# A change to a kernel

A Trainium2 kernel in raw Bass. Each change is traced through the code before it is run; then its result is given, and at the end why.

## The inputs

From the reference program:

~~~python
kernel_name = 'mk_lm_tower_d2_tok_ids2048_r4_48239a'
~~~

The reference program's inputs, by name, type and shape:

~~~text
x: int32 [8, 256]
L0_tok_Wq: float32 [4, 512, 128]
L0_tok_Wk: float32 [4, 512, 128]
L0_attn_Wr: float32 [2048, 512]
L0_attn_Wk: float32 [2048, 512]
L0_attn_Wv: float32 [2048, 512]
L0_attn_Wo: float32 [512, 2048]
L0_attn_time_decay: float32 [16, 128]
L0_attn_time_first: float32 [16, 128]
L0_attn_time_mix_k: float32 [1, 1, 512]
L0_attn_time_mix_v: float32 [1, 1, 512]
L0_attn_time_mix_r: float32 [1, 1, 512]
L0_ffn_w1: float32 [2048, 512]
L0_ffn_b1: float32 [2048]
L0_ffn_w2: float32 [512, 2048]
L0_ffn_b2: float32 [512]
L1_attn_Wq: float32 [512, 2048]
L1_attn_Wk: float32 [512, 2048]
L1_attn_Wv: float32 [512, 2048]
L1_attn_Wo: float32 [2048, 512]
L1_ffn_lut: float32 [16]
L1_ffn_gate_idx: int32 [1376, 512]
L1_ffn_up_idx: int32 [1376, 512]
L1_ffn_down_idx: int32 [512, 1376]
~~~

## The kernel

This version passes the check below. Parts that the changes do not touch are left out, as marked.

~~~python
from contextlib import ExitStack
import concourse.bass as bass
from concourse import mybir
ALU = mybir.AluOpType
ACT = mybir.ActivationFunctionType
AX = mybir.AxisListType
F32 = mybir.dt.float32
F16 = mybir.dt.float16
BF16 = mybir.dt.bfloat16
I32 = mybir.dt.int32
I16 = mybir.dt.int16
P = 128
B, S, D = 8, 256, 512
KT = D // P
NTOK = B * S
NT = NTOK // P
CH = 512
NC = NTOK // CH
TPC = CH // P
LAYERS = 4
HEADS = 16
FF = 2048
GLU = 1376
PW = 2048
# ... lines 25 to 29 left out
M_GROUPS = HEADS // 4
# ... lines 31 to 54 left out
def build(nc, a):
    with ExitStack() as ctx:
        def sb(name, shape, dt):
            return ctx.enter_context(nc.sbuf_tensor(name, shape, dt))
        def sem(name):
            return ctx.enter_context(nc.semaphore(name))
# ... lines 61 to 70 left out
        stat = sb("stat", [P, TPC, 6], F32)
# ... lines 72 to 80 left out
        ps = ctx.enter_context(nc.psum_tensor("ps", [P, 8, 512], F32))
# ... lines 82 to 89 left out
        tokT = [act_T(0), act_T(1)]
# ... lines 91 to 100 left out
        stg_full = [sem(f"stg_full{i}") for i in range(2)]
        consts_in, rest_in, b2_in = (sem(x) for x in (
            "consts_in", "rest_in", "b2_in"))
        w_ready, tw_hi, pet_in = (sem(x) for x in (
            "w_ready", "tw_hi", "pet_in"))
        setup_done, abs_done, wsum_ps, scale_done, b2_added = (sem(x) for x in (
            "setup_done", "abs_done", "wsum_ps", "scale_done", "b2_added"))
        dve_chain, act_chain, pool_chain, dec_chain = (sem(x) for x in (
            "dve_chain", "act_chain", "pool_chain", "dec_chain"))
        enc32, enc_hi, enc_lo, row32, row_hi, row_lo = (sem(x) for x in (
            "enc32", "enc_hi", "enc_lo", "row32", "row_hi", "row_lo"))
        ew_ps, ew_hi, ew_lo, p1_hi, p1_lo = (sem(x) for x in (
            "ew_ps", "ew_hi", "ew_lo", "p1_hi", "p1_lo"))
        pt_ps, pt_hi, pt_lo, pr_ps, pr_hi, pr_lo = (sem(x) for x in (
            "pt_ps", "pt_hi", "pt_lo", "pr_ps", "pr_hi", "pr_lo"))
        q_ps, k_ps, q_hi, k_hi, q_split, k_split = (sem(x) for x in (
            "q_ps", "k_ps", "q_hi", "k_hi", "q_split", "k_split"))
        scored, masked, row_max, exps, inv_sum, probs = (sem(x) for x in (
            "scored", "masked", "row_max", "exps", "inv_sum", "probs"))
        pT_ps, pT_hi, pT_split = (sem(x) for x in (
            "pT_ps", "pT_hi", "pT_split"))
        to_ps, to_free = (sem(x) for x in (
            "to_ps", "to_free"))
        ln_stat, ln_rstd, ln_x_ready, ln_T, ln_hi, ln_done = (sem(x) for x in (
            "ln_stat", "ln_rstd", "ln_x_ready", "ln_T", "ln_hi", "ln_done"))
        mix_tmp, mix_y, mix_hi, mix_lo = (sem(x) for x in (
            "mix_tmp", "mix_y", "mix_hi", "mix_lo"))
        r_ps, k2_ps, v_ps = (sem(x) for x in (
            "r_ps", "k2_ps", "v_ps"))
        r_sb, k_sb, kv_sb, scan_done, s_sb, o32_sb, o_hi, o_lo = (sem(x) for x in (
            "r_sb", "k_sb", "kv_sb", "scan_done", "s_sb", "o32_sb", "o_hi", "o_lo"))
        rw_hi, rw_lo, rw_out, rw_acc = (sem(x) for x in (
            "rw_hi", "rw_lo", "rw_out", "rw_acc"))
        rw_stored = [sem(f"rw_stored{i}") for i in range(2)]
        rw32_in = [sem(f"rw32_in{i}") for i in range(2)]
        rw_in = [sem(f"rw_in{i}") for i in range(4)]
        wo_ps, wo_acc = (sem(x) for x in (
            "wo_ps", "wo_acc"))
        idx_in, dec_out = (sem(x) for x in (
            "idx_in", "dec_out"))
        gidx_in, gdec_mask, gdec_leaf, gdec_done = (sem(x) for x in (
# ... lines 142 to 149 stand in the diff
            "ga_ps", "up_ps", "silu_sb", "prod_sb", "gl_hi", "gl_lo"))
        out_sem, tick = (sem(x) for x in (
            "out_sem", "tick"))
        te, ve, se, ge = nc.tensor, nc.vector, nc.scalar, nc.gpsimd
# ... lines 154 to 156 left out
        def weight_slot(stage, g):
            if stage == "ffn":
                return wa[:, g * 4096:g * 4096 + 4096]
            b_slot = planes[:, 2:4, :].rearrange("p a b -> p (a b)")
            return b_slot if g % 2 == 0 else wa[:, :]
        def halves(slot, piece, n=PW):
            at = piece * 2 * PW
            return [slot[:, at:at + n], slot[:, at + PW:at + PW + n]]
        def pe_project(u, bank, done, w, x, between=None):
            for kt in range(KT):
                if kt == 1 and between is not None:
                    between()
                for n, (i, j) in enumerate(PASSES):
                    mm = te.matmul(ps[:, bank, :], w(i, kt), x(j, kt), start=(kt == 0 and n == 0),
                                   stop=(kt == KT - 1 and n == 2))
            mm.then_inc(done, 1)
        def pe_scores(pe, u):
            pe.wait_ge(q_split, u + 1)
            pe.wait_ge(k_split, u + 1)
            for b in range(2):
# ... lines 177 to 181 left out
                for n, (i, j) in enumerate(PASSES):
                    mm = te.matmul(second, qs[i][:, t0 + P:t0 + S], ks[j][:, t0:t0 + S], start=(n == 0), stop=(n == 2))
            mm.then_inc(scored, 1)
        def pe_transpose_probs(pe, u):
            pe.wait_ge(probs, u + 1)
            for b in range(2):
                for i in range(3):
                    at = b * 384 + i * P
                    mm = te.transpose(ps[:, 4 + b, i * P:i * P + P], prob[:, at:at + P], ident[:, :])
            mm.then_inc(pT_ps, 1)
        def act_q(act, u):
            act.wait_ge(q_ps, u + 1)
            se.activation(qs[0], ps[:, 0, :], ACT.Copy, scale=SCALE).then_inc(q_hi, 1)
        def act_k(act, u):
            act.wait_ge(k_ps, u + 1)
            se.activation(ks[0], ps[:, 1, :], ACT.Copy).then_inc(k_hi, 1)
        def dve_q(dve, u):
            dve.wait_ge(q_hi, u + 1)
            ve.scalar_tensor_tensor(qs[1], ps[:, 0, :], SCALE, qs[0], ALU.mult, ALU.subtract).then_inc(q_split, 1)
        def dve_k(dve, u):
            dve.wait_ge(k_hi, u + 1)
            ve.tensor_tensor(ks[1], ps[:, 1, :], ks[0], ALU.subtract).then_inc(k_split, 1)
        def dve_max(dve, u):
            dve.wait_ge(scored, u + 1)
            mask = causal.rearrange("p (b k) -> p b k", b=1).to_broadcast([P, 2, P])
            for x in (ps[:, 2, 0:S].rearrange("p (b k) -> p b k", b=2), ps[:, 3, :].rearrange("p (b k) -> p b k", b=2)[:, :, P:S]):
                ins = ve.tensor_tensor(x, x, mask, ALU.add)
            ins.then_inc(masked, 1)
            dve.wait_ge(masked, u + 1)
            ve.tensor_reduce(nmax[:, 0:2], ps[:, 2, 0:S].rearrange("p (b k) -> p b k", b=2), AX.X, ALU.max, negate=True)
            ve.tensor_reduce(nmax[:, 2:4], ps[:, 3, :].rearrange("p (b k) -> p b k", b=2), AX.X, ALU.max, negate=True).then_inc(row_max, 1)
# ... lines 213 to 231 left out
        def act_pT(act, u):
            act.wait_ge(pT_ps, u + 1)
            se.activation(pT[0].rearrange("p (b k) -> p b k", b=2), pT_view, ACT.Copy).then_inc(pT_hi, 1)
        def dve_pT(dve, u):
            dve.wait_ge(pT_hi, u + 1)
            ve.tensor_tensor(pT[1].rearrange("p (b k) -> p b k", b=2), pT_view,
                             pT[0].rearrange("p (b k) -> p b k", b=2), ALU.subtract).then_inc(pT_split, 1)
# ... lines 239 to 245 left out
        TOK_W = wa[:, 8192:16384].rearrange("p (i l q k d) -> p i l q k d", i=2, l=LAYERS, q=2, k=KT)
# ... lines 247 to 264 left out
        def tok_project(pe, u):
# ... lines 266 to 277 left out
            for q, done in ((0, q_ps), (1, k_ps)):
                for b in range(2):
# ... lines 280 to 282 left out
                    for n, (i, j) in enumerate(PASSES):
                        mm = te.matmul(ps[:, q, b * S + P:b * S + S], ew_tile(l, i, c * TPC + 2 * b + 1)[:, q * P:q * P + P],
                                       p_cols(j, c, b)[:, S:384], start=False, stop=(n == 2))
                mm.then_inc(done, 1)
        def tok_ew(pe, u, b):
            l, c = TOK[u]
            k = nth(l, c, (0, 1, 2)) - 1
            if b == 0:
# ... lines 291 to 294 left out
                if u > LN_UNIT:
                    pe.wait_ge(ln_done, TPC)
# ... lines 297 to 300 left out
            for z in range(2):
                tt = c * TPC + 2 * b + z
                for kt in range(KT):
                    for n, (i, j) in enumerate(PASSES):
                        mm = te.matmul(ps[:, 6 + b, z * S:z * S + S].rearrange("p (q d) -> p q d", q=2),
                                       tokT[j][:, kt, tt * P:tt * P + P], TOK_W[:, i, l + 1, :, kt, :],
                                       start=(kt == 0 and n == 0), stop=(kt == KT - 1 and n == 2))
            mm.then_inc(ew_ps, 1)
        def tok_pt(pe, u):
# ... lines 310 to 315 left out
            for b in range(2):
# ... lines 317 to 321 left out
                for n, (x, y) in enumerate(PASSES):
                    mm = te.matmul(at[:, S:384], p_rows(x, c, b)[:, S:384], pT[y][:, t0 + S:t0 + 384], start=(n == 0), stop=(n == 2))
            mm.then_inc(pt_ps, 1)
        def tok_pr(pe, u):
            l, c = TOK[u]
            for b in range(2):
# ... lines 328 to 333 left out
                for n, (x, y) in enumerate(PASSES):
                    mm = te.matmul(at[:, 0:P], pT[y][:, t0:t0 + P], p_rows(x, c, b)[:, 0:P], start=(n == 0), stop=(n == 2))
            mm.then_inc(pr_ps, 1)
        TOK_OUT = [1, 3, 0, 2]
        def tok_out(pe, c):
            u = OUT_AT[c]
            if c == 0:
                pe.wait_ge(row_lo, NT)
            if c > 1:
                pe.wait_ge(ln_done, TPC)
# ... lines 344 to 346 left out
            for n, i in enumerate(TOK_OUT):
# ... lines 348 to 352 left out
                for z, (kk, at) in enumerate(terms):
                    for m, (x, y) in enumerate(PASSES):
                        mm = te.matmul(ps[:, 6 + n % 2, :], p_cols(y, c, b)[:, at:at + P], encR(x, kk),
                                       start=(z == 0 and m == 0), stop=(z == len(terms) - 1 and m == 2))
                mm.then_inc(to_ps, 1)
        def ln_x(e):
            if 4 <= e < 16:
                return middle(*((0, 2), (0, 3), (1, 0), (1, 1))[e % 4]).rearrange("p (k t) -> p k t", k=2)
            if e < 44:
                x = planes[:, (0 if e < 4 else 4) + e % 4 // 2, :].bitcast(F32).rearrange("p (k t) -> p k t", k=KT)
                at = (CH if e < 4 else 0) // 2
# ... lines 364 to 372 stand in the diff
        def ln_dve_chunk(dve, f, c, chain):
# ... lines 374 to 379 stand in the diff
            ve.tensor_scalar(rstd[:, c * TPC:c * TPC + TPC], mv[:, c * TPC:c * TPC + TPC, 1], EPS, None, ALU.add).then_inc(ln_stat, 1)
        def ln_pool_chunk(pool, f, c):
            pool.wait_ge(ln_stat, 4 * f + c + 1)
            r = rstd[:, c * TPC:c * TPC + TPC]
            ge.tensor_tensor(r, r, half[:, :], ALU.pow).then_inc(ln_rstd, 1)
        def ln_dve_x(dve, f, c, j):
            e = 16 * f + 4 * c + j
            tt = c * TPC + j
            if j == 0:
                dve.wait_ge(ln_rstd, 4 * f + c + 1)
            if e >= 4:
                dve.wait_ge(ln_T, e - 3)
            ve.tensor_scalar(ln_x(e), h[:, tt, :].rearrange("p (k t) -> p k t", k=2), mv[:, tt, 0:1], rstd[:, tt:tt + 1], ALU.subtract,
                             ALU.mult).then_inc(ln_x_ready, 1)
# ... lines 394 to 401 stand in the diff
        def ln_act(act, f, c, j):
            e = 16 * f + 4 * c + j
            tt = c * TPC + j
            act.wait_ge(ln_T, e + 1)
            src = ln_bank(e).rearrange("p (k t) -> p k t", k=KT)
            se.activation(tokT[0][:, :, tt * P:tt * P + P], src, ACT.Copy).then_inc(ln_hi, 1)
        def ln_dve_lo(dve, f, c, j):
            e = 16 * f + 4 * c + j
            tt = c * TPC + j
            dve.wait_ge(ln_hi, e + 1 - 16)
            src = ln_bank(e).rearrange("p (k t) -> p k t", k=KT)
            ve.tensor_tensor(tokT[1][:, :, tt * P:tt * P + P], src, tokT[0][:, :, tt * P:tt * P + P],
                             ALU.subtract).then_inc(ln_done, 1)
        def ln_chunk(eng, part, f, c):
            for j in range(TPC):
                part(eng, f, c, j)
        def last_pair(eng, p, pairs):
            return eng.If(p > pairs - 2)
        def first_pair(eng, p):
            return eng.If(p < 1)
        O_GL = 0
        def out_tile(pe, n, bank, pairs):
            pe.wait_ge(wo_acc, n + 1)
            for m, (x, y) in enumerate(pairs):
                mm = te.matmul(ps[:, bank, :], x, y, start=(m == 0), stop=(m == len(pairs) - 1))
            mm.then_inc(wo_ps, 1)
        def accumulate(dve, n, bank, tt):
            dve.wait_ge(wo_ps, n + 5)
            ve.tensor_tensor(h[:, tt, :], ps[:, bank, :], h[:, tt, :], ALU.add).then_inc(wo_acc, 1)
# ... lines 431 to 475 left out
        MO_PAIRS = M_GROUPS // 2
# ... lines 477 to 491 left out
        def rw_pe_proj(pe, c, n):
# ... lines 493 to 498 left out
            for what, done, free in ((0, r_ps, r_sb), (1, k2_ps, k_sb), (2, v_ps, kv_sb)):
                if t > 0:
                    pe.wait_ge(free, t)
                for kt in range(KT):
                    for z, (i, j) in enumerate(PASSES):
                        mm = te.matmul(ps[:, what, :], rw_w(q, what, i, kt, m), mix[what][j][:, kt, at:at + CH],
                                       start=(kt == 0 and z == 0), stop=(kt == KT - 1 and z == 2))
                mm.then_inc(done, 1)
        def rw_pe_out(pe, c, n):
# ... lines 508 to 511 left out
            for j in range(TPC):
                for z, (x, y) in enumerate(PASSES):
                    mm = te.matmul(ps[:, 4 + j, :], oT[t % 4][x][:, j * P:j * P + P], rw_wo(q, y, m),
                                   start=(n == 0 and z == 0), stop=(n == HEADS - 1 and z == 2))
            mm.then_inc(rw_out, 1)
# ... lines 517 to 526 left out
        def rw_act(act, c, n):
# ... lines 528 to 531 left out
            se.activation(r_buf, ps[:, 0, :], ACT.Sigmoid).then_inc(r_sb, 1)
# ... lines 533 to 535 left out
            se.activation(k_buf, ps[:, 1, :], ACT.Copy).then_inc(k_sb, 1)
# ... lines 537 to 539 left out
            se.activation(oT[t % 4][0], o_buf, ACT.Copy).then_inc(o_hi, 1)
# ... lines 541 to 571 left out
        def rw_dve_lo(dve, t):
            dve.wait_ge(o_hi, t + 1)
            ve.tensor_tensor(oT[t % 4][1], o_buf, oT[t % 4][0], ALU.subtract).then_inc(o_lo, 1)
        def rw_dve_acc(dve, c):
            dve.wait_ge(rw_out, HEADS * (c + 1))
            for j in range(TPC):
# ... lines 578 to 585 stand in the diff
            i = 0
            for c in range(NC):
                for n in range(HEADS):
# ... lines 589 to 591 left out
                    if c < NC - 1:
                        if n == 2:
                            ln_dve_chunk(dve, 0, c + 1, chain)
                        if n == 3:
                            ln_chunk(dve, ln_dve_x, 0, c + 1)
                        if 8 <= n < 8 + KT:
                            mix_dve(dve, c + 1, n - 8)
                    if (c, n) in LN_FF:
                        f1 = LN_FF.index((c, n))
                        dve.wait_ge(rw_acc, TPC * (f1 + 1))
                        ln_dve_chunk(dve, 1, f1, chain)
                    if c == NC - 1:
                        if n >= 4:
                            ln_dve_lo(dve, 1, (n - 4) // TPC, (n - 4) % TPC)
# ... lines 606 to 683 left out
        def gdec_pool_split(pool, b):
# ... lines 685 to 690 left out
            ge.tensor_tensor(lo, x, hi, ALU.subtract).then_inc(gfree, 1)
        def split(pool, k, before, dst, nth, n=PW):
# ... lines 693 to 697 left out
            for x in range(0, n, CH):
                ins = ge.tensor_tensor(dst[1][:, x:x + CH], stg[:, k, x:x + CH], dst[0][:, x:x + CH], ALU.subtract)
            ins.then_inc(w_ready, 1)
        f32_buf = [w32(i * 512, 512) for i in range(2)]
        NF = NC * HEADS
        FF_LAG, FF_BUF = 4, 6
        gT = [[w16(1024 + (n * 2 + i) * 256, 512) for i in range(2)] for n in range(FF_BUF)]
        magic = 1.5 * 2.0 ** 23
        def ff_pe_proj(pe, t):
            c, k = t // HEADS, t % HEADS
            g, m = k // 4, k % 4
            slot = weight_slot("ffn", g)
            if c == 0 and m == 0:
                pe.wait_ge(w_ready, WR_FF + 2 * g + 1)
            if k == 0:
                pe.wait_ge(ln_done, 16 + 4 * (c + 1))
            if t < 3:
                pe.wait_ge((r_sb, k_sb, kv_sb)[t], NC * HEADS)
            else:
                pe.wait_ge(g32, t - 2)
            for kt in range(KT):
                at = kt * CH + m * P
                for x in range(2):
                    mm = te.matmul(ps[:, t % 3, :], slot[:, at:at + P], tokT[x][:, kt, c * CH:c * CH + CH],
                                   start=(kt == 0 and x == 0), stop=(kt == KT - 1 and x == 1))
            mm.then_inc(h_ps, 1)
        def ff_pe_out(pe, t):
            c, k = t // HEADS, t % HEADS
            g, m = k // 4, k % 4
            slot = weight_slot("ffn", g)
            if c == 0 and m == 0:
# ... lines 729 to 741 stand in the diff
            if t == 0:
                act.wait_ge(o_lo, NC * HEADS)
            elif t > 1:
                act.wait_ge(g_lo, t - 1)
            se.activation(f32_buf[t % 2], ps[:, t % 3, :], ACT.Gelu, bias=par[:, C_B1 + t % HEADS:C_B1 + t % HEADS + 1]).then_inc(g32, 1)
            act.wait_ge(g32, t + 1)
            if t >= FF_BUF:
                act.wait_ge(ff_out, t - FF_BUF + 1)
            se.activation(gT[t % FF_BUF][0], f32_buf[t % 2], ACT.Copy).then_inc(g_hi, 1)
        def ff_dve(dve, t):
# ... lines 752 to 760 stand in the diff
            if tt == 0:
                dve.wait_ge(b2_in, 16)
            x = h[:, tt, :].rearrange("p (k t) -> p k t", k=2)
            ve.tensor_tensor(x, x, b2row, ALU.add).then_inc(b2_added, 1)
        def ff_ln(t):
            c, k = t // HEADS, t % HEADS
# ... lines 767 to 769 left out
        def ff_pe(pe):
            for t in range(NF):
                ff_pe_proj(pe, t)
                if t < 2:
                    rw_pe_out(pe, NC - 1, HEADS - 2 + t)
                if t >= FF_LAG:
                    ff_pe_out(pe, t - FF_LAG)
                if ff_ln(t):
                    ln_pe(pe, *ff_ln(t))
            ff_pe_out(pe, NF - FF_LAG)
            pe.wait_ge(g32, NF)
# ... lines 781 to 787 stand in the diff
                ff_act(act, t)
                if ff_ln(t):
                    ln_act(act, *ff_ln(t))
        def ff_dve_all(dve, chain):
            i = DEC_BLOCKS - len(FF_DEC)
            for t in range(NF):
                c, k = t // HEADS, t % HEADS
# ... lines 795 to 797 left out
                if c > 0 and k == FF_LAG - 1:
                    ff_dve_acc(dve, c - 1)
                if k == 4:
# ... lines 801 to 803 left out
                    else:
                        dve.wait_ge(ff_acc, TPC * c)
                    ln_dve_chunk(dve, f, x, chain)
# ... lines 807 to 832 left out
        MU = LAYERS * NC
        vT = [[planes[:, 4, (q * 2 + i) * 2048:(q * 2 + i) * 2048 + 2048].rearrange("p (t d) -> p t d", t=TPC) for i in range(2)] for q in range(2)]
        oH = [[[planes[:, 5, ((q * 4 + j) * 2 + i) * 512:((q * 4 + j) * 2 + i) * 512 + 512] for i in range(2)] for j in range(4)] for q in range(2)]
        VB, OB, FB = 7, 6, 7
        def mo_u(p, s, j):
            return p * 32 + MU + 4 * s + j
        def mo_q(pe, p, s, j, which, between=None):
            g, c = s // 4, s % 4
            slot = weight_slot("moba", g)
            u = mo_u(p, s, j)
# ... lines 843 to 860 stand in the diff
            pe.wait_ge(mo_lo, p * 32 + 4 * s)
            pe.wait_ge(mw_acc, p * 32 + 4 * s + tt + 4)
            q = (s - 1) % 2
            pairs = [(oH[q][j][x][:, tt * P:tt * P + P], halves(prev_slot, 3)[y][:, j * D:j * D + D]) for j in range(4) for x, y in PASSES]
# ... lines 865 to 871 stand in the diff
                pe.wait_ge(mo_lo, n)
                pe.wait_ge(mw_acc, n + 4)
            pairs = [(oH[1][j][x][:, tt * P:tt * P + P], halves(slot, 3)[y][:, j * D:j * D + D]) for j in range(4) for x, y in PASSES]
            for z, (x, y) in enumerate(pairs):
                mm = te.matmul(ps[:, TAIL_BANK[tt], :], x, y, start=(z == 0), stop=(z == len(pairs) - 1))
            mm.then_inc(mw_ps, 1)
        def mo_pv(pe, p, s, j):
            u = mo_u(p, s, j)
            pe.wait_ge(pT_split, u + 1)
            for b in range(2):
                for z, (x, y) in enumerate(PASSES):
                    te.matmul(ps[:, OB, b * S:b * S + S], vT[s % 2][x][:, 2 * b, j * P:j * P + P], pT[y][:, b * 384:b * 384 + S],
                              start=(z == 0), stop=False)
                for z, (x, y) in enumerate(PASSES):
                    mm = te.matmul(ps[:, OB, b * S + P:b * S + S], vT[s % 2][x][:, 2 * b + 1, j * P:j * P + P],
                                   pT[y][:, b * 384 + S:b * 384 + 384], start=False, stop=(z == 2))
            mm.then_inc(mo_ps, 1)
        def mo_rounds(eng, body):
            with eng.Fori(0, MO_PAIRS) as p:
                for s in range(8):
                    nstep = (p, s + 1) if s < 7 else (p + 1, 0)
                    cond = None if s < 7 else p < MO_PAIRS - 1
                    for j in range(4):
                        nround = (p, s, j + 1) if j < 3 else (*nstep, 0)
# ... lines 896 to 913 stand in the diff
                    pe.wait_ge(mv_lo, p * 32 + 4 * (s + 1) + j + 1)
                else:
# ... lines 916 to 927 stand in the diff
                act_q(act, mo_u(*nround))
            with Maybe(act, scond):
                mo_act_v(act, *nstep, j)
            act_pT(act, u)
            with Maybe(act, rcond):
                act_k(act, mo_u(*nround))
# ... lines 934 to 951 stand in the diff
                mo_dve_v(dve, *nstep, j)
            dve_pT(dve, u)
            with Maybe(dve, rcond):
                dve_k(dve, mo_u(*nround))
            n = p * 32 + 4 * s + j
            dve.wait_ge(mo_hi, n + 1)
# ... lines 958 to 966 stand in the diff
        sg_buf = [w32(i * 512, 512) for i in range(2)]
        hT = [[[w16(1024 + ((q * 4 + m) * 2 + i) * 256, 512) for i in range(2)] for m in range(4)] for q in range(2)]
        def glu_halves(g, piece):
            if g < 2:
                return halves(weight_slot("glu", g), piece)
            if piece == 2:
                return [stg[:, 0, i * 1024:i * 1024 + 1024].bitcast(F16) for i in range(2)]
            slot = weight_slot("glu", 1 - piece)
            return [slot[:, 6 * PW + i * PW:7 * PW + i * PW] for i in range(2)]
        def gl_rows(g, m):
            return G_LAST if g == 2 and m == 2 else P
        def gl_pe_proj(pe, t):
# ... lines 979 to 981 left out
            elif c == 0:
                pe.wait_ge(gfree, GDEC_BLOCKS)
            for m in range(G_TILES[g]):
# ... lines 985 to 990 stand in the diff
                    for kt in range(KT):
                        for z, (i, j) in enumerate(PASSES):
                            at = kt * W + m * P
                            mm = te.matmul(ps[:, bank, :], glu_halves(g, piece)[i][:, at:at + P],
# ... lines 995 to 1000 stand in the diff
            for j in range(TPC):
                pairs = []
                for m in range(G_TILES[g]):
                    r = gl_rows(g, m)
                    pairs += [(hT[t % 2][m][x][0:r, j * P:j * P + P], glu_halves(g, 2)[y][0:r, m * D:m * D + D]) for x, y in PASSES]
                out_tile(pe, O_GL + 4 * t + j, 6 + j % 2, pairs)
        def gl_act(act, t):
            g, c = GL_T[t]
            for m in range(G_TILES[g]):
# ... lines 1010 to 1013 left out
                se.activation(sg_buf[n % 2], ps[:, 2 * (n % 2), :], ACT.Silu).then_inc(silu_sb, 1)
                act.wait_ge(prod_sb, n + 1)
# ... lines 1016 to 1021 stand in the diff
                n = gl_base(t) + m
                dve.wait_ge(silu_sb, n + 1)
                dve.wait_ge(up_ps, n + 1)
# ... lines 1025 to 1030 stand in the diff
            act.wait_ge(ln_T, e + 1)
            if c < 2 and j == 0:
                act.wait_ge(setup_done, c + 1)
# ... lines 1034 to 1037 left out
            se.activation(x_buf(c)[:, :, b, at:at + P], src, ACT.Copy).then_inc(ln_done, 1)
# ... lines 1039 to 1041 left out
        def mix_dve(dve, c, kt):
            def lo(x):
                dve.wait_ge(mix_hi, x + 1)
                ve.tensor_tensor(mix_dst(x, 1), mix_out(x), mix_dst(x, 0), ALU.subtract).then_inc(mix_lo, 1)
            q, x = 4 * c + kt, x_buf(c)
            if kt == 0:
                dve.wait_ge(ln_done, 4 * c + 4)
            if q >= 2:
                dve.wait_ge(mix_y, 3 * (q - 1))
            ve.tensor_tensor(mix_t(c, q % 2), x[:, kt, :, 1:257], x[:, kt, :, 0:256], ALU.subtract).then_inc(mix_tmp, 1)
# ... lines 1052 to 1062 left out
        def mix_act(act, c, kt):
            for e in range(12 * c + 3 * kt, 12 * c + 3 * kt + 3):
                act.wait_ge(mix_y, e + 1)
                se.activation(mix_dst(e, 0), mix_out(e), ACT.Copy).then_inc(mix_hi, 1)
        def rw_split_act(act, j):
            act.wait_ge(rw_stored[j % 2], 16 * (j // 2 + 1))
            for x in range(2):
                act.wait_ge(rw32_in[x], 16 * (j + 1))
                at = j % 2 * 2 * PW + x * RW_HALF
                se.activation(wa[:, at:at + RW_HALF], stg[:, 0, x * RW_HALF:x * RW_HALF + RW_HALF], ACT.Copy).then_inc(rw_hi, 1)
        def rw_split_pool(pool, j):
            at = j % 2 * 2 * PW
            for z in range(2):
                pool.wait_ge(rw_hi, 2 * j + z + 1)
                for x in range(z * RW_HALF, z * RW_HALF + RW_HALF, CH):
                    ins = ge.tensor_tensor(wa[:, at + PW + x:at + PW + x + CH], stg[:, 0, x:x + CH], wa[:, at + x:at + x + CH], ALU.subtract)
# ... lines 1079 to 1084 left out
        def tok_pe(pe):
            pe.wait_ge(w_ready, 1)
            for kt in range(KT):
                pe.wait_ge(enc_lo, kt + 1)
                for q, done in ((0, q_ps), (1, k_ps)):
                    for n, (i, j) in enumerate(PASSES):
                        mm = te.matmul(ps[:, q, :], TOK_W[:, i, 0, q, kt, :], tokT[j][:, kt, 0:CH], start=(kt == 0 and n == 0),
                                       stop=(kt == KT - 1 and n == 2))
                    if kt == KT - 1:
                        mm.then_inc(done, 1)
# ... lines 1095 to 1124 left out
        def tok_act_out(act, c):
            for n, i in enumerate(TOK_OUT):
                act.wait_ge(to_ps, TPC * c + n + 1)
                se.activation(h[:, c * TPC + i, :], ps[:, 6 + n % 2, :], ACT.Copy).then_inc(to_free, 1)
# ... lines 1129 to 1310 left out
        def _(sp):
# ... lines 1312 to 1349 left out
            def load_rw(q):
                if q < 2:
                    if q == 0:
                        sp.wait_ge(ew_ps, 2 * (MU - NC))
# ... lines 1354 to 1360 left out
                elif q == 3:
                    sp.wait_ge(to_ps, NT)
# ... lines 1363 to 1409 left out
            sp.wait_ge(rw_out, HEADS * NC)
# ... lines 1411 to 1432 left out
            for i in range(6):
                n = (G_WIDTH if i % 3 < 2 else D_WIDTH)[i // 3]
                if i == 5:
                    sp.wait_ge(mo_ps, MO_PAIRS * 32)
                    sp.wait_ge(mw_ps, 8 + MO_PAIRS * 32)
                    sp.dma_start(gdec_idx, a["glu_idx"][:, GDEC_AT:G_COLS]).then_inc(gidx_in, 16)
# ... lines 1439 to 1448 stand in the diff
                pool.wait_ge(tw_hi, i + 1)
                for x in range(0, 1024, CH):
                    ins = ge.tensor_tensor(tok_w_dst(i, 1)[:, x:x + CH], stg[:, i % 2, x:x + CH], tok_w_dst(i, 0)[:, x:x + CH], ALU.subtract)
                ins.then_inc(w_ready, 1)
            for u in range(MU):
                for r in ROWS_AT.get(u, ()):
                    pool.wait_ge(row_hi, r + 1)
                    ge.tensor_tensor(encR(1, r), tok_tmp[r % 4], encR(0, r), ALU.subtract).then_inc(row_lo, 1)
# ... lines 1457 to 1459 left out
            def ffn_piece(g, k):
                dst = weight_slot("ffn", g)[:, k * PW:k * PW + PW]
                ternary(pool, k, P_FF[k] + g, k, dst, 2 * g + k)
            def slot_free(slot):
                last = max(q for q in range(RW_UNITS) if RW_SLOT[q] == slot)
# ... lines 1465 to 1483 left out
            pool.wait_ge(rw_out, HEADS * NC)
# ... lines 1485 to 1489 left out
            pool.wait_ge(ff_out, NF)
# ... lines 1491 to 1494 left out
            def gl_w(g):
                for k in range(3):
                    i = 3 * g + k
                    n = (G_WIDTH if k < 2 else D_WIDTH)[g]
                    split(pool, i % 2, P_GL[i % 2] + i // 2, halves(weight_slot("glu", g), k, n), PC_MO + 16 + i, n)
# ... lines 1500 to 1507 left out
        def _(act):
            tok_act(act)
            se.activation(wtmp[:, :], par[:, C_DECAY:C_DECAY + HEADS], ACT.Exp).then_inc(act_chain, 1)
            act.wait_ge(act_chain, 1)
            se.activation(wdec[:, :], wtmp[:, :], ACT.Exp, scale=-1.0).then_inc(act_chain, 1)
            rw_act_all(act)
            ff_act_all(act)
# ... lines 1515 to 1531 stand in the diff
            def chain(ins):
                k[0] += 1
                ins.then_inc(dve_chain, 1)
                dve.wait_ge(dve_chain, k[0])
            ve.memset(ones, 1.0)
            ve.memset(wsum[:, :], 0.0).then_inc(wo_ps, 4)
            ve.memset(half[:, :], -0.5).then_inc(wo_acc, 2)
# ... lines 1539 to 1541 left out
            ve.memset(stat[:, :, :], 0.0).then_inc(dec_chain, 1)
            ve.memset(mv[:, :, :], 0.0).then_inc(mw_ps, 8)
            ve.memset(rstd[:, :], 0.0).then_inc(mw_acc, 8)
            def setup():
# ... lines 1546 to 1549 left out
                chain(ve.tensor_copy(tok_rows, tok_rows_i))
            dve.wait_ge(consts_in, 48)
            tok_dve(dve, chain, setup)
            dve.wait_ge(wsum_ps, 1)
            chain(ve.tensor_reduce(wsc[:, 0:2], ps[:, 7, 0:8].rearrange("p (w g) -> p w g", w=2), AX.X, ALU.add))
            chain(ve.tensor_scalar(wsc[:, 2:4], wsc[:, 0:2], 1.0 / (FF * D), 1e-8, ALU.mult, ALU.max))
            ve.reciprocal(wsc[:, 4:6], wsc[:, 2:4]).then_inc(scale_done, 1)
            dve.wait_ge(to_free, NT)
# ... lines 1558 to 1563 left out
            dve.wait_ge(act_chain, 2)
            rw_dve_all(dve, chain)
            rw_dve_lo(dve, HEADS * NC - 1)
# ... lines 1567 to 1596 stand in the diff
                    if at in (0, 2, 4):
                        gdec_dve_mask(dve, b)
                    if at in (0, 2, 5):
                        gdec_dve_leaves(dve, b)
                    if at in (1, 3, 6):
# ... lines 1602 to 1611 stand in the diff
                    gdec_step(t, 4 + j)
            for j in range(TPC):
                accumulate(dve, O_GL + 44 + j, 6 + j % 2, 12 + j)
        @block.tensor
        def _(pe):
            tok_pe(pe)
            pe.wait_ge(abs_done, 2 * F_GROUPS)
            pe.wait_ge(to_free, NT)
            te.matmul(ps[:, 7, 0:8], ones, wsum[:, :], start=True, stop=True).then_inc(wsum_ps, 1)
# ... lines 1621 to 1646 stand in the diff
    import concourse.bacc as bacc
    from concourse.bass_utils import run_bass_kernel_spmd
    x = np.asarray(inputs["x"])
# ... lines 1650 to 1692 left out
        np.eye(P, dtype=f), np.where(i[None, :] > i[:, None], f(-1e30), f(0)),
# ... lines 1694 to 1708 left out
~~~

## The check

Each version is built for the chip and then run in the instruction-level simulator with its race detector on. The run must end, and the outputs must be finite and agree with the reference within bounds. A version can fail by a data race, a semaphore race, a deadlock, NaN or inf, wrong values, a read of memory that it has not written, or a refusal by the build. The simulator fills memory that was never written with NaN and refuses most reads of bytes that still belong to an earlier tile.

## Change 1, to the kernel above

~~~diff
--- before.py
+++ after.py
@@ -142,8 +142,8 @@
             "gidx_in", "gdec_mask", "gdec_leaf", "gdec_done"))
         gsplit, gfree = (sem(x) for x in (
             "gsplit", "gfree"))
-        h_ps, g32, g_hi, g_lo, ff_out, ff_acc = (sem(x) for x in (
-            "h_ps", "g32", "g_hi", "g_lo", "ff_out", "ff_acc"))
+        h_ps, g32, g_hi, g_lo, ff_out, ff_bank, ff_acc = (sem(x) for x in (
+            "h_ps", "g32", "g_hi", "g_lo", "ff_out", "ff_bank", "ff_acc"))
         mv_ps, mv_hi, mv_lo, mo_ps, mo_hi, mo_lo, mw_ps, mw_acc = (sem(x) for x in (
             "mv_ps", "mv_hi", "mv_lo", "mo_ps", "mo_hi", "mo_lo", "mw_ps", "mw_acc"))
         ga_ps, up_ps, silu_sb, prod_sb, gl_hi, gl_lo = (sem(x) for x in (
@@ -364,9 +364,13 @@
                 return x[:, 2 * (e % 2):2 * (e % 2) + 2, at:at + CH // 2]
             return w32(5382 + e % 4 * 512, 512).rearrange("p (k t) -> p k t", k=2)
         def ln_bank(e):
-            if 4 <= e < 48:
-                return ps[:, 3 if e < 44 else 6, :]
-            return ps[:, (6 if e < 4 else 4) + e % 2, :]
+            if e < 4:
+                return ps[:, 6 + e % 2, :]
+            if e < 44:
+                return ps[:, 3, :]
+            if e < 48:
+                return ps[:, (7, 4, 5, 6)[e - 44], :]
+            return ps[:, 4 if e < 56 else 4 + e % 2, :]
         def middle(plane, kt):
             at = kt * NTOK + CH
             return planes[:, plane, at:at + 2 * CH].bitcast(F32)
@@ -374,6 +378,8 @@
             for j in range(TPC):
                 ins = ve.bn_stats(stat[:, j, :], h[:, c * TPC + j, :])
             chain(ins)
+            ln_dve_rstd(dve, f, c, chain)
+        def ln_dve_rstd(dve, f, c, chain):
             for j in range(TPC):
                 ins = ve.bn_aggr(mv[:, c * TPC + j, :], stat[:, j, :])
             chain(ins)
@@ -394,8 +400,10 @@
         def ln_pe(pe, f, c, j):
             e = 16 * f + 4 * c + j
             pe.wait_ge(ln_x_ready, e + 1)
-            if e >= 2:
-                pe.wait_ge(ln_done, e if 4 <= e < 48 else e - 1)
+            if 4 <= e <= 44 or 48 <= e < 57:
+                pe.wait_ge(ln_done, e)
+            elif 2 <= e < 4 or e >= 57:
+                pe.wait_ge(ln_done, e - 1)
             for kt in range(KT):
                 mm = te.transpose(ln_bank(e)[:, kt * P:kt * P + P], ln_x(e)[:, kt // 2, kt % 2 * P:kt % 2 * P + P], ident[:, :])
             mm.then_inc(ln_T, 1)
@@ -578,8 +586,8 @@
                 x = h[:, c * TPC + j, :]
                 ve.tensor_tensor(x, ps[:, 4 + j, :], x, ALU.add).then_inc(rw_acc, 1)
         RW_DEC = [(0, 1, 3, 4, 5, 6, 7, 12, 13, 14, 15), (0, 1, 3, 4, 5, 6, 7, 12, 13, 14, 15),
-                  (0, 1, 3, 4, 5, 6, 7, 12, 13, 14, 15), (0, 3, 6, 9, 12, 15)]
-        FF_DEC = (3, 11, 17, 20, 25, 28, 33, 36, 41)
+                  (0, 1, 3, 4, 5, 6, 7, 12, 13, 14, 15), (0, 3, 6, 8, 11, 13)]
+        FF_DEC = (3, 15, 17, 21, 31, 34, 38, 47, 50)
         LN_FF = [(NC - 2, 14), (NC - 1, 3), (NC - 1, 7)]
         assert sum(map(len, RW_DEC)) + len(FF_DEC) == DEC_BLOCKS
         def rw_dve_all(dve, chain):
@@ -729,13 +737,15 @@
                 pe.wait_ge(w_ready, WR_FF + 2 * g + 2)
             if t == 0:
                 pe.wait_ge(rw_acc, TPC * NC)
-            elif k == 0:
-                pe.wait_ge(ff_acc, TPC * c)
             pe.wait_ge(g_lo, t + 1)
             for j in range(TPC):
+                if c > 0 and k == 0:
+                    pe.wait_ge(ff_acc, TPC * (c - 1) + j + 1)
                 for x in range(2):
                     mm = te.matmul(ps[:, 4 + j, :], gT[t % FF_BUF][x][:, j * P:j * P + P], slot[:, PW + m * D:PW + m * D + D],
                                    start=(k == 0 and x == 0), stop=(k == HEADS - 1 and x == 1))
+                if k == HEADS - 1 and j < TPC - 1:
+                    mm.then_inc(ff_bank, 1)
             mm.then_inc(ff_out, 1)
         def ff_act(act, t):
             act.wait_ge(h_ps, t + 1)
@@ -752,9 +762,12 @@
             dve.wait_ge(g_hi, t + 1)
             ve.tensor_tensor(gT[t % FF_BUF][1], f32_buf[t % 2], gT[t % FF_BUF][0], ALU.subtract).then_inc(g_lo, 1)
         def ff_dve_acc(dve, c):
-            dve.wait_ge(ff_out, HEADS * (c + 1))
             dve.wait_ge(b2_added, TPC * (c + 1))
             for j in range(TPC):
+                if j < TPC - 1:
+                    dve.wait_ge(ff_bank, (TPC - 1) * c + j + 1)
+                else:
+                    dve.wait_ge(ff_out, HEADS * (c + 1))
                 x = h[:, c * TPC + j, :]
                 ve.tensor_tensor(x, ps[:, 4 + j, :], x, ALU.add).then_inc(ff_acc, 1)
         def ff_dve_b2(dve, tt):
@@ -781,7 +794,10 @@
             pe.wait_ge(w_ready, WR_MO + 4)
             mo_q(pe, 0, 0, 0, 0)
             mo_q(pe, 0, 0, 0, 1)
-            for t in range(NF - FF_LAG + 1, NF):
+            ff_pe_out(pe, NF - FF_LAG + 1)
+            pe.wait_ge(ln_done, 44)
+            mo_v(pe, 0, 0, 0, V_FIRST[0])
+            for t in range(NF - FF_LAG + 2, NF):
                 ff_pe_out(pe, t)
         def ff_act_all(act):
             for t in range(NF):
@@ -843,18 +859,19 @@
             pe_project(u, which, k_ps if which else q_ps,
                        lambda i, kt: halves(slot, which)[i][:, kt * CH + j * P:kt * CH + j * P + P],
                        lambda i, kt: tokT[i][:, kt, c * CH:c * CH + CH], between)
-        def mo_v(pe, p, s, j):
+        V_FIRST = [3, 4, 5, 6]
+        def mo_v(pe, p, s, j, bank=VB):
             g, c = s // 4, s % 4
             slot = weight_slot("moba", g)
             if c == 0 and j == 0 and not (isinstance(p, int) and s == 0):
                 pe.wait_ge(w_ready, p * 8 + WR_MO + 4 * g + 4)
-            pe.wait_ge(mv_lo, p * 32 + 4 * s + j)
             if not (isinstance(p, int) and s == 0):
+                pe.wait_ge(mv_lo, p * 32 + 4 * s + j)
                 pe.wait_ge(mw_acc, p * 32 + 4 * s + j)
             tt = c * TPC + j
             for kt in range(KT):
                 for z, (x, y) in enumerate(PASSES):
-                    mm = te.matmul(ps[:, VB, :], tokT[x][:, kt, tt * P:tt * P + P], halves(slot, 2)[y][:, kt * CH:kt * CH + CH],
+                    mm = te.matmul(ps[:, bank, :], tokT[x][:, kt, tt * P:tt * P + P], halves(slot, 2)[y][:, kt * CH:kt * CH + CH],
                                    start=(kt == 0 and z == 0), stop=(kt == KT - 1 and z == 2))
             mm.then_inc(mv_ps, 1)
         def mo_out(pe, p, s, tt, prev_slot):
@@ -865,7 +882,7 @@
             for z, (x, y) in enumerate(pairs):
                 mm = te.matmul(ps[:, FB, :], x, y, start=(z == 0), stop=(z == len(pairs) - 1))
             mm.then_inc(mw_ps, 1)
-        TAIL_BANK = [FB, 0, 1, 2]
+        TAIL_BANK = [FB, OB, 2, 3]
         def mo_out_tail(pe, tt, slot):
             n = MO_PAIRS * 32
             if tt == 0:
@@ -896,18 +913,23 @@
                         body(p, s, j, nround, nstep, cond if j == 3 else None, cond)
         def mo_pe(pe, p, s, j, nround, nstep, rcond, scond):
             u = mo_u(p, s, j)
+            def transposes():
+                if s > 6 or (s == 6 and j > 0):
+                    with last_pair(pe, p, MO_PAIRS):
+                        pe.wait_ge(ln_done, 24 + 4 * s + j)
+                pe_transpose_probs(pe, u)
             with Maybe(pe, rcond):
                 mo_q(pe, *nround, 0)
+            if s == 0 and j == 0:
+                pe.wait_ge(ln_done, 48)
             with Maybe(pe, scond):
                 mo_v(pe, *nstep, j)
             if rcond is None:
-                mo_q(pe, *nround, 1, lambda: pe_transpose_probs(pe, u))
+                mo_q(pe, *nround, 1, transposes)
             else:
-                pe_transpose_probs(pe, u)
+                transposes()
                 with Maybe(pe, rcond):
                     mo_q(pe, *nround, 1)
-            if s == 0 and j == 0:
-                pe.wait_ge(ln_done, 48)
             mo_pv(pe, p, s, j)
             with Maybe(pe, (p > 0) if s == 0 else None):
                 if s < 7:
@@ -916,12 +938,15 @@
                     with Maybe(pe, scond):
                         pe.wait_ge(mv_lo, p * 32 + 4 * (s + 1) + j + 1)
                 mo_out(pe, p, s, j, weight_slot("moba", ((s - 1) % 8) // 4))
+            if s >= 6:
+                with last_pair(pe, p, MO_PAIRS):
+                    ln_pe(pe, 3, s - 6, j)
             with Maybe(pe, rcond):
                 pe_scores(pe, mo_u(*nround))
-        def mo_act_v(act, p, s, j):
+        def mo_act_v(act, p, s, j, bank=VB):
             n = p * 32 + 4 * s + j
             act.wait_ge(mv_ps, n + 1)
-            se.activation(vT[s % 2][0][:, j, :], ps[:, VB, :], ACT.Copy).then_inc(mv_hi, 1)
+            se.activation(vT[s % 2][0][:, j, :], ps[:, bank, :], ACT.Copy).then_inc(mv_hi, 1)
         def mo_act(act, p, s, j, nround, nstep, rcond, scond):
             u = mo_u(p, s, j)
             with Maybe(act, rcond):
@@ -934,18 +959,24 @@
             n = p * 32 + 4 * s + j
             act.wait_ge(mo_ps, n + 1)
             se.activation(oH[s % 2][j][0], ps[:, OB, :], ACT.Copy).then_inc(mo_hi, 1)
+            if s >= 6:
+                with last_pair(act, p, MO_PAIRS):
+                    ln_act(act, 3, s - 6, j)
             with Maybe(act, rcond):
                 act_exp(act, mo_u(*nround))
-        def mo_dve_v(dve, p, s, j):
+        def mo_dve_v(dve, p, s, j, bank=VB):
             n = p * 32 + 4 * s + j
             dve.wait_ge(mv_hi, n + 1)
-            ve.tensor_tensor(vT[s % 2][1][:, j, :], ps[:, VB, :], vT[s % 2][0][:, j, :], ALU.subtract).then_inc(mv_lo, 1)
+            ve.tensor_tensor(vT[s % 2][1][:, j, :], ps[:, bank, :], vT[s % 2][0][:, j, :], ALU.subtract).then_inc(mv_lo, 1)
         def mo_dve_acc(dve, p, s, tt, bank=FB):
             dve.wait_ge(mw_ps, p * 32 + 4 * s + tt + 5)
             x = h[:, ((s - 1) % 4) * TPC + tt, :]
             ve.tensor_tensor(x, ps[:, bank, :], x, ALU.add).then_inc(mw_acc, 1)
-        def mo_dve(dve, p, s, j, nround, nstep, rcond, scond):
+        def mo_dve(dve, p, s, j, nround, nstep, rcond, scond, chain):
             u = mo_u(p, s, j)
+            if s >= 6:
+                with last_pair(dve, p, MO_PAIRS):
+                    ln_dve_x(dve, 3, s - 6, j)
             with Maybe(dve, rcond):
                 dve_q(dve, mo_u(*nround))
             with Maybe(dve, scond):
@@ -958,9 +989,18 @@
             ve.tensor_tensor(oH[s % 2][j][1], ps[:, OB, :], oH[s % 2][j][0], ALU.subtract).then_inc(mo_lo, 1)
             with Maybe(dve, (p > 0) if s == 0 else None):
                 mo_dve_acc(dve, p, s, j)
+            if s >= 6:
+                with last_pair(dve, p, MO_PAIRS):
+                    ln_dve_lo(dve, 3, s - 6, j)
             with Maybe(dve, rcond):
                 dve_max(dve, mo_u(*nround))
                 dve_norm(dve, mo_u(*nround))
+            if s >= 5:
+                with last_pair(dve, p, MO_PAIRS):
+                    dve.wait_ge(mw_acc, 8 + 49 + 4 * (s - 5) + j)
+                    chain(ve.bn_stats(stat[:, j, :], h[:, (s - 5) * TPC + j, :]))
+                    if j == TPC - 1:
+                        ln_dve_rstd(dve, 3, s - 5, chain)
         GL_T = [(g, c) for g in range(3) for c in range(NC)]
         def gl_base(t):
             return sum(G_TILES[g] for g, _ in GL_T[:t])
@@ -985,6 +1025,8 @@
                 n = gl_base(t) + m
                 if n >= 2:
                     pe.wait_ge(prod_sb, n - 1)
+                elif n == 1:
+                    pe.wait_ge(mw_acc, 8 + 64)
                 W = G_TILES[g] * P
                 for piece, done in ((0, ga_ps), (1, up_ps)):
                     bank = 2 * (n % 2) + piece
@@ -995,6 +1037,8 @@
                                            tokT[j][:, kt, c * CH:c * CH + CH], start=(kt == 0 and z == 0),
                                            stop=(kt == KT - 1 and z == 2))
                     mm.then_inc(done, 1)
+                if t == 1:
+                    ln_pe(pe, 3, 3, m)
         def gl_pe_out(pe, t):
             g, c = GL_T[t]
             pe.wait_ge(gl_lo, gl_base(t + 1))
@@ -1016,6 +1060,8 @@
                 if m == 0 and t >= 2:
                     act.wait_ge(wo_ps, O_GL + 4 * t)
                 se.activation(hT[t % 2][m][0], sg_buf[n % 2], ACT.Copy).then_inc(gl_hi, 1)
+                if t == 1:
+                    ln_act(act, 3, 3, m)
         def gl_dve(dve, t, between):
             g, c = GL_T[t]
             for m in range(G_TILES[g]):
@@ -1025,6 +1071,8 @@
                 ve.tensor_tensor(sg_buf[n % 2], sg_buf[n % 2], ps[:, 2 * (n % 2) + 1, :], ALU.mult).then_inc(prod_sb, 1)
                 dve.wait_ge(gl_hi, n + 1)
                 ve.tensor_tensor(hT[t % 2][m][1], sg_buf[n % 2], hT[t % 2][m][0], ALU.subtract).then_inc(gl_lo, 1)
+                if t == 1:
+                    ln_dve_lo(dve, 3, 3, m)
                 between(t, m)
         def mix_act_copy(act, f, c, j):
             e = 16 * f + 4 * c + j
@@ -1439,10 +1487,13 @@
                 sp.wait_ge(w_ready, WR_GL + i - 1)
                 sp.dma_start(stg[:, i % 2, 0:n], dec_dram[:, at:at + n]).then_inc(stg_full[i % 2], 16)
                 at += n
-            for c in range(NC):
+            for c in range(NC - 1):
                 sp.wait_ge(wo_acc, 2 + O_GL + 4 * (2 * NC + c) + 4)
                 sp.dma_start(a["out"][:, c * TPC:c * TPC + TPC, :], h[:, c * TPC:c * TPC + TPC, :]).then_inc(out_sem, 16)
-            sp.wait_ge(out_sem, 16 * NC)
+            for tt in range(NT - TPC, NT):
+                sp.wait_ge(wo_acc, 2 + O_GL + 4 * 2 * NC + tt + 1)
+                sp.dma_start(a["out"][:, tt:tt + 1, :], h[:, tt:tt + 1, :]).then_inc(out_sem, 16)
+            sp.wait_ge(out_sem, 16 * (NC - 1 + TPC))
         @block.gpsimd
         def _(pool):
             for i in range(LAYERS):
@@ -1515,17 +1566,14 @@
             act.wait_ge(g_lo, NF)
             act_q(act, MU)
             act_k(act, MU)
-            mo_act_v(act, 0, 0, 0)
+            for j in range(TPC):
+                mo_act_v(act, 0, 0, j, V_FIRST[j])
+            ln_chunk(act, ln_act, 2, NC - 1)
             act_exp(act, MU)
-            for j in range(1, TPC):
-                mo_act_v(act, 0, 0, j)
-            ln_chunk(act, ln_act, 2, NC - 1)
             mo_rounds(act, lambda *x: mo_act(act, *x))
-            ln_chunk(act, ln_act, 3, 0)
+            ln_chunk(act, ln_act, 3, 2)
             for t in range(len(GL_T)):
                 gl_act(act, t)
-                if t < NC - 1:
-                    ln_chunk(act, ln_act, 3, t + 1)
         @block.vector
         def _(dve):
             k = [0]
@@ -1567,30 +1615,29 @@
             ff_dve_all(dve, chain)
             dve_q(dve, MU)
             dve_k(dve, MU)
+            mo_dve_v(dve, 0, 0, 0, V_FIRST[0])
             ff_dve_acc(dve, NC - 1)
-            mo_dve_v(dve, 0, 0, 0)
-            dve_max(dve, MU)
             dve.wait_ge(ff_acc, TPC * NC)
             ln_dve_chunk(dve, 2, NC - 1, chain)
+            mo_dve_v(dve, 0, 0, 1, V_FIRST[1])
+            mo_dve_v(dve, 0, 0, 2, V_FIRST[2])
+            ln_chunk(dve, ln_dve_x, 2, NC - 1)
+            mo_dve_v(dve, 0, 0, 3, V_FIRST[3])
+            dve_max(dve, MU)
+            ln_chunk(dve, ln_dve_lo, 2, NC - 1)
             dve_norm(dve, MU)
-            for j in range(1, TPC):
-                mo_dve_v(dve, 0, 0, j)
-            ln_chunk(dve, ln_dve_x, 2, NC - 1)
-            ln_chunk(dve, ln_dve_lo, 2, NC - 1)
-            def mo_dve_round(p, s, j, *rest):
-                mo_dve(dve, p, s, j, *rest)
-                if s >= 5 and j == 3:
-                    with last_pair(dve, p, MO_PAIRS):
-                        dve.wait_ge(mw_acc, 8 + 52 + 4 * (s - 5))
-                        ln_dve_chunk(dve, 3, s - 5, chain)
-            mo_rounds(dve, mo_dve_round)
-            ln_chunk(dve, ln_dve_x, 3, 0)
-            for tt in range(TPC):
-                mo_dve_acc(dve, MO_PAIRS, 0, tt, TAIL_BANK[tt])
-            ln_chunk(dve, ln_dve_lo, 3, 0)
+            mo_rounds(dve, lambda *x: mo_dve(dve, *x, chain))
+            ln_chunk(dve, ln_dve_x, 3, 2)
+            ln_dve_lo(dve, 3, 2, 0), ln_dve_lo(dve, 3, 2, 1)
+            mo_dve_acc(dve, MO_PAIRS, 0, 0, TAIL_BANK[0])
+            ln_dve_lo(dve, 3, 2, 2)
+            mo_dve_acc(dve, MO_PAIRS, 0, 1, TAIL_BANK[1])
+            ln_dve_lo(dve, 3, 2, 3)
+            mo_dve_acc(dve, MO_PAIRS, 0, 2, TAIL_BANK[2])
+            mo_dve_acc(dve, MO_PAIRS, 0, 3, TAIL_BANK[3])
             dve.wait_ge(mw_acc, 8 + 64)
             ln_dve_chunk(dve, 3, 3, chain)
-            ln_chunk(dve, ln_dve_x, 3, 1)
+            ln_chunk(dve, ln_dve_x, 3, 3)
             def gdec_step(t, at):
                 b = 3 * t - 2 + (at // 2 if at < 4 else 2) if t > 0 else 0
                 if b < GDEC_BLOCKS and (t > 0 or at >= 4):
@@ -1602,10 +1649,6 @@
                         gdec_dve_pick(dve, b)
             for t in range(len(GL_T)):
                 gl_dve(dve, t, gdec_step)
-                if t < NC - 1:
-                    ln_chunk(dve, ln_dve_lo, 3, t + 1)
-                if t < NC - 2:
-                    ln_chunk(dve, ln_dve_x, 3, t + 2)
                 for j in range(TPC):
                     if t > 0:
                         accumulate(dve, O_GL + 4 * (t - 1) + j, 6 + j % 2, GL_T[t - 1][1] * TPC + j)
@@ -1621,26 +1664,31 @@
             pe.wait_ge(scale_done, 1)
             rw_pe(pe)
             ff_pe(pe)
-            pe.wait_ge(ff_acc, TPC * NC)
-            mo_v(pe, 0, 0, 0)
+            pe.wait_ge(mv_lo, 1)
             pe_scores(pe, MU)
             for j in range(1, TPC):
-                mo_v(pe, 0, 0, j)
-            ln_chunk(pe, ln_pe, 2, NC - 1)
+                pe.wait_ge(ff_acc, TPC * (NC - 1) + j)
+                mo_v(pe, 0, 0, j, V_FIRST[j])
+            for j in range(TPC):
+                if j == 0:
+                    pe.wait_ge(ff_acc, TPC * NC)
+                else:
+                    pe.wait_ge(mv_lo, j + 1)
+                ln_pe(pe, 2, NC - 1, j)
             mo_rounds(pe, lambda *x: mo_pe(pe, *x))
-            for tt in range(TPC):
-                mo_out_tail(pe, tt, weight_slot("moba", 1))
-            ln_chunk(pe, ln_pe, 3, 0)
-            pe.wait_ge(ln_done, 52)
+            ln_pe(pe, 3, 2, 0), ln_pe(pe, 3, 2, 1)
+            mo_out_tail(pe, 0, weight_slot("moba", 1))
+            ln_pe(pe, 3, 2, 2)
+            mo_out_tail(pe, 1, weight_slot("moba", 1))
+            ln_pe(pe, 3, 2, 3)
+            mo_out_tail(pe, 2, weight_slot("moba", 1))
+            mo_out_tail(pe, 3, weight_slot("moba", 1))
             gl_pe_proj(pe, 0)
-            ln_chunk(pe, ln_pe, 3, 1)
             for t in range(len(GL_T)):
                 if t < len(GL_T) - 1:
-                    if t + 1 < NC:
+                    if t in (1, 2):
                         pe.wait_ge(ln_done, 48 + 4 * (t + 2))
                     gl_pe_proj(pe, t + 1)
-                if t + 2 < NC:
-                    ln_chunk(pe, ln_pe, 3, t + 2)
                 gl_pe_out(pe, t)
 def kernel(**inputs):
     import numpy as np
~~~

### Trace

1. Hunks in order.
- Semaphore `ff_bank` added.
- `ln_bank`: e=44..47 use banks 7,4,5,6; e=48..55 bank 4; e≥56 banks 4/5.
- `ln_dve_chunk` split, `ln_dve_rstd` factored out.
- `ln_pe` waits on `ln_done` reworked.
- `RW_DEC` and `FF_DEC` positions moved.
- `ff_pe_out` waits `ff_acc` per bank and increments `ff_bank`; `ff_dve_acc` waits per bank.
- `mo_v(0,0,0,0)` hoisted into `ff_pe`, with `V_FIRST=[3,4,5,6]`.
- `TAIL_BANK=[7,6,2,3]`.
- Last norm for chunks 0 and 1 moved into the last pair's s=6,7, chunk 2 around the tail, chunk 3 into gated unit t=1.
- Last output DMA cut in four; start and end sequences on ACT, DVE and PE reordered.

2. Names and counts. `ff_bank` is created with six siblings. The printed semaphores number about 116, below the 256 on the core, of which some are reserved. `VB` stands above `mo_v`, so the default `bank=VB` resolves; `V_FIRST` is read only when the blocks run. The new lists have 6 and 9 entries, equal to the old ones, so the `DEC_BLOCKS` assert holds. The decode body and SP's waits on it are left out. What shows is only that blocks move inside the same DVE loops.

3. FFN banks. PE at k=15 increments `ff_bank` for j=0,1,2, so chunk c reaches 3c+j+1, which is the value `ff_dve_acc` waits for; j=3 uses `ff_out` 16(c+1). The next chunk's j=0 with `start` waits `ff_acc` 4(c-1)+1, j=3 waits 4c. For c=1: 1..4. DVE reads bank 4 while PE writes bank 5, which are different banks. Deadlock? DVE accumulates c-1 at t=16c+3; PE needs it in out(16c), issued at its t=16c+4. No cycle.

4. Early `mo_v(0,0,0,0)` in bank 3. The last user is e=43; `pe.wait_ge(ln_done, 44)` closes it. Chunk 0 of `tokT` is complete at 36. The V copy goes to plane 4, where `ln_x(40)` lay; ACT already waited `ln_T` up to 44 in its FFN normalisations. The weights are covered by `w_ready, WR_MO + 4`.

5. Rest of the start. Scores write banks 2 and 3: bank 2 is free by `g32` NF, bank 3 by `mv_lo` 1. `mo_v` j=1,2,3 write banks 4,5,6 after `ff_acc` 13,14,15, each exactly that bank's accumulate. e=44 writes bank 7 after `ff_acc` 16. e=45,46,47 write banks 4,5,6 after `mv_lo` 2,3,4, matching V tiles 1,2,3. Thus the absence of a `ln_done` wait at 45..47 is covered.

6. Does the start deadlock? DVE: v0, acc 13..16, stats, v1, v2, x44..47, v3, max, lo44..47, norm. x47 waits `ln_T` 44, already met. PE's e=47 waits `mv_lo` 4, which DVE gives after x47. ACT: v0..v3, then ln 44..47, then exp. Exp waits for row_max, given before the lo's; the lo's wait ACT's ln. DVE norm waits exps and comes after the lo's. No cycle.

7. First round. PE waits `ln_done` 48 before `mo_v` in bank 7 and before transposes into 4 and 5, all of which held e=44..46. Bank 6 (e=47) is written later by `mo_pv`. Only `mo_q` into bank 0 precedes the wait; no norm tile uses that bank.

8. Statistics in the loop. `MO_PAIRS` is 2. After acc (p,s,tt), `mw_acc` is 32p+4s+tt+5. At p=1, s=5, j it is 57+j; the wait is 8+49+j=57+j. At s=7: 65+j on both sides. The tile is `(s-5)*TPC+j`, and the accumulate wrote chunk (s-1)%4=s-5. Chunk 0's final contribution is that of s=4, added at s=5, so it is final. The `chain` count advances only inside `last_pair`, once at run time, as static values require. `stat[:, j]` is reused for s=6 after the aggregate's chain wait.

9. Normalising in s=6,7. x48 waits `ln_rstd` 13 (stats of s=5) and `ln_T` 45; x52 waits 14 and `ln_T` 49. PE writes bank 4 after `mo_pv`, which waited `pT_split` u+1, so both readers of the transposes are done. The next transposes wait `ln_done` 24+4s+j: at (6,1) 49, at (7,0) 52, at (7,3) 55. These equal e+1 of the preceding tile. `ln_pe` e=48..56 also waits `ln_done` e.

10. Is `tokT` still wanted? At s=6 tile j of chunk 0 is written after `ln_T`; its last Q/K/V reads were for s=4, earlier on PE, and matmuls complete in order. s=7 writes chunk 1, last read for s=5. Fine.

11. `ln_x(e)` for e≥48 sits at `w32(5382 + ...)`. Could it overlap `prob`, `pT`, `qs` or `ks`, now live? Their definitions are left out. The old code wrote e=44..47 there after `dve_norm(MU)` while `prob` was live, which excludes `prob` only. The place of `pT` is not printed, nor is pool's order of `ln_pool_chunk(3, c)` against `gl_w`. Both remain unseen.

12. Order within a late body. DVE: x, q, v, pT, k, oH lo, acc, ln lo, max, norm. PE: q, v, k with transposes, pv, out, ln, scores. ACT: q, v, pT, k, oH, ln, exp. Acc needs `mo_out`, before `ln_pe`; ln lo needs ACT's ln, which needs `ln_pe`. Scores follow on PE without needing the lo. No loop of waits. At p=1, s=7, j=3, `rcond` is false and only the ln parts run.

13. Tail. PE: 56 (bank 4, `ln_done` 56), 57 (bank 5), tail0 bank 7, 58 (wait 57), tail1 bank 6, 59 (wait 58), tail2 bank 2, tail3 bank 3. Tail0 waits `mo_lo` 64 and `mw_acc` 68; the last round leaves 32+28+3+5=68. Bank 6's last reader is `mo_lo` 64. Banks 2 and 3 were read before `probs`, which PE awaited. DVE: lo56, lo57, acc0, lo58, acc1, lo59, acc2, acc3; `mw_ps` 69..72 match. Each PE wait is met by an earlier DVE item.

14. Gated units. The `ln_done` 52 wait is gone, but `ln_pe(58)` and `ln_pe(59)` waited 57 and 58, so chunks 0 and 1 (up to 56) are ordered for units 0 and 1. n=0 uses banks 0 and 1, untouched by the tail now; n=1 uses 2 and 3 after `mw_acc` 72, which also frees 6 and 7 for `out_tile`. Unit 1: eleven tiles of 128 for GLU 1376, and the last tile is `g == 2 and m == 2`, so group 0 has four tiles and m covers 60..63. e=62 waits `ln_done` 61, given in DVE's m=0 of that unit, whose projection is already issued. e=63 waits 62, given in m=1. Units 2 and 3 wait 60 and 64, exactly chunks 2 and 3.

15. Output. Final accumulates n=44..47 leave `wo_acc` 47..50; the DMA for tt=12 waits 2+32+13=47, tt=15 waits 50. Seven DMAs give 112, and the final wait is 16*7.

16. Weighing. Every visible bank handover and count closes. The riskiest new access is the norm transpose into bank 4 between probability transposes, closed by `pe.wait_ge(ln_done, 24 + 4 * s + j)` on one side and `pT_split` on the other. Residual risk lies in the `w32` overlap, pool order and the decode body with SP's waits on it, all unprinted. The forecast is a pass.

Verdict before the run: it passes the check (chance of passing: 80 in 100).

### Result

The version passed the check. It also gave the right result on a Trainium2 chip.

## Why change 1 passed

A near version failed with a data race:

~~~text
PsumBankConflict: PSUM bank conflict (core 0): PE WRITE(ps) and the earlier DVE READ(ps) both use PSUM bank 0, partitions 0-31, and nothing orders them: the earlier instruction is DVE instruction #2721 and engine PE is only synchronized with DVE instructions through #2718.
Prior Instruction I-8336 : DVE TensorTensor wait:S[mw_ps]>=70 out=[dt.float32@h_set+6656:[[8192, 128], [1, 512]]] in=[dt.float32@ps_set:[[4096, 128], [1, 512]], dt.float32@h_set+6656:[[8192, 128], [1, 512]]] op=AluOpType.add  update:S[mw_acc]++1
[cut]
~~~

From that version to this one:

~~~diff
--- before.py
+++ after.py
@@ -883,5 +883,5 @@
                 mm = te.matmul(ps[:, FB, :], x, y, start=(z == 0), stop=(z == len(pairs) - 1))
             mm.then_inc(mw_ps, 1)
-        TAIL_BANK = [FB, 0, 1, 2]
+        TAIL_BANK = [FB, OB, 2, 3]
         def mo_out_tail(pe, tt, slot):
             n = MO_PAIRS * 32
@@ -1026,4 +1026,6 @@
                 if n >= 2:
                     pe.wait_ge(prod_sb, n - 1)
+                elif n == 1:
+                    pe.wait_ge(mw_acc, 8 + 64)
                 W = G_TILES[g] * P
                 for piece, done in ((0, ga_ps), (1, up_ps)):
~~~

The easiest place to break is the hand-over from the tail to the first gated projection. The old code ran all four tail accumulates before the norm's `ln_dve_lo` and made PE take `pe.wait_ge(ln_done, 52)`, so the projection's writes were ordered behind them. The change interleaves them and drops that wait. PE's last `ln_done` wait is now 58, from `ln_pe(pe, 3, 2, 3)`, and DVE gives 58 before even the first tail accumulate.

The near version kept `TAIL_BANK = [FB, 0, 1, 2]`. Its message names the accumulate with `wait:S[mw_ps]>=70`, tile 13 (6656 / 512), reading bank 0. That is tt=1. PE was synchronized only through #2718, likely the `ln_done` 58 subtract. The PE write is likely `gl_pe_proj` n=0.

The passing version uses `TAIL_BANK = [FB, OB, 2, 3]`, so n=0 in banks 0 and 1 meets no tail tile, and n=1 in banks 2 and 3 is held by `pe.wait_ge(mw_acc, 8 + 64)`. That also covers banks 6 and 7 before `out_tile`. The rule, from the Trainium skill's PSUM page and the message, is that two engines on one bank and quadrant need an order.

The trace in hindsight. The forecast was right. One remark is false, without effect on the verdict: step 12 says that at p=1, s=7, j=3 "only the ln parts run", but the probability transposes, `mo_pv`, `mo_out` and their ACT and DVE parts are not under `rcond` or `scond` and run there too. Steps 13 and 14 decided it: "n=0 uses banks 0 and 1, untouched by the tail now", and n=1 waits `mw_acc` 72. Recounted: the four accumulates raise `mw_acc` from 68 to 72, and the last PE norm wait is 58. Step 14 saw that `ln_done` 52 was gone but weighed it only for `tokT`; it did not say that this wait had also ordered the tail accumulates. Step 16 called the bank 4 transposes riskiest, while the near run failed at the tail. Step 11 left the `w32` overlap and the pool order open, and step 2 the decode body and SP's waits on it, all on left-out lines; the passing check found no fault there.

To carry over. When a change interleaves accumulates with norm steps and removes a semaphore wait, list every PSUM bank reader that the removed wait ordered, and find for each a disjoint bank or an order, such as a wait that still stands or a new one, before the next matmul there.
